# A change to a kernel

A Trainium2 kernel in raw Bass. Each change is traced through the code before it is run; then its result is given, and at the end why.

## The inputs

From the reference program:

~~~python
kernel_name = 'mk_gps_d1_gnn_r8_d6d706'
~~~

The reference program's inputs, by name, type and shape:

~~~text
x: float32 [1250, 512]
src: int32 [21250]
dst: int32 [21250]
L0_gnn_W_l: float32 [512, 512]
L0_gnn_b_l: float32 [512]
L0_gnn_W_r: float32 [512, 512]
L0_gnn_gamma: float32 [512]
L0_gnn_beta: float32 [512]
L0_mix_qkv_weight: float32 [1536, 512]
L0_mix_proj_weight: float32 [512, 512]
L0_mix_proj_bias: float32 [512]
L0_ffn_Wq: float32 [2048, 512]
L0_ffn_bq: float32 [2048]
L0_ffn_ln_g: float32 [256]
L0_ffn_ln_b: float32 [256]
L0_ffn_keys0: float32 [256, 128]
L0_ffn_keys1: float32 [256, 128]
L0_ffn_expert_down: float32 [65536, 512]
L0_ffn_expert_up: float32 [65536, 512]
~~~

## The kernel

This version passes the check below. Parts that the changes do not touch are left out, as marked.

~~~python
from contextlib import ExitStack
import concourse.bass as bass
from concourse import mybir
def build(nc, x, src, dst, W_l, b_l, W_r, gamma, beta, qkv_w, proj_w, proj_b,
          Wq, bq, ln_g, ln_b, keys0, keys1, e_down, e_up, out):
    dt = mybir.dt
    F32, F16, BF16, I32, U32, I16 = dt.float32, dt.float16, dt.bfloat16, dt.int32, dt.uint32, dt.int16
    ALU = mybir.AluOpType
    ACT = mybir.ActivationFunctionType
    AX = mybir.AxisListType
    ds = bass.ds
    N, D = x.shape
    T = 125
    NT = N // T
    KC = D // 128
    E = src.shape[0]
    NC = E // T
    CH = NC // 2
    AB = 418
    AW = 3 * AB
    EPS = 1e-5
    EPS_DEN = 1e-15
    H, QD = 8, 256
    TK = 16
    NK = keys0.shape[0]
    ROWS = [TK // (i + 1) for i in range(TK)]
    OFF = [sum(ROWS[:i]) for i in range(TK)]
    C = sum(ROWS)
    PAIRS = ((0, 1), (1, 2), (2, 3), (3, 4), (4, 5), (5, 8), (8, 16))
    GC = 4
    GROUPS_MAX = -(-NC // GC)
    RING = 2
    LO, HI = 64, 8
    TP = 126
    CODE = 512
    WSCALE = 1024.0
    LOWEST = -3.0e38
    LEAST_NORM = 1e-12
    ctx = ExitStack()
    with ctx:
        def sb(name, shape, dtype=F32):
            return ctx.enter_context(nc.sbuf_tensor(name, shape, dtype))
        def sem(name):
            return ctx.enter_context(nc.semaphore(name))
        ps = ctx.enter_context(nc.psum_tensor("ps", [128, 8, 512], F32))
# ... lines 46 to 48 left out
        projT = sb("projT", [128, KC, D])
# ... lines 50 to 53 left out
        P = arena[0:T, 0:5120].rearrange("p (t d) -> p t d", d=D)
        R = arena[0:T, 5120:10240].rearrange("p (t d) -> p t d", d=D)
        qT = arena[:, 10240:15240].rearrange("p (g n) -> p g n", n=N)
# ... lines 57 to 59 left out
        kS = arena[0:T, 20360:20872]
        vS = arena[0:T, 20872:21384]
        bl_bc = arena[0:T, 21384:21896]
        pb_bc = arena[0:T, 21896:22408]
        Mb = arena[:, 22408:22920].rearrange("p (g c) -> p g c", g=4)
        Kb = arena[:, 22920:23432].rearrange("p (g c) -> p g c", g=4)
# ... lines 66 to 107 left out
        AT = side[0:T, 2 * AW:2 * AW + NT * T].rearrange("p (s t) -> p s t", s=NT)
# ... lines 109 to 124 left out
        den = xnT[:, 0, :, :]
        pin = xnT[:, 1, :, :]
# ... lines 127 to 143 left out
        GT = hT1[:, :, :]
# ... lines 145 to 150 left out
        norms = ps[0:T, 6, 488:504]
        scores_seen, sums_open, kv_closed, gelu_open, bq_split, Wq_centered, ssq_ready = map(
            sem, "scores_seen sums_open kv_closed gelu_open bq_split Wq_centered ssq_ready".split())
        kss_ready, krs_ready, var1_ready, rstd1_ready, yvar_ready, yrstd_ready, qvar_ready, qrstd_ready, nvar_ready, \
            nrstd_ready = map(sem, ("kss_ready krs_ready var1_ready rstd1_ready yvar_ready yrstd_ready qvar_ready "
                                    "qrstd_ready nvar_ready nrstd_ready").split())
        x_loaded, edges_loaded, small_loaded, keys_loaded, up_loaded, bq_loaded = map(
            sem, "x_loaded edges_loaded small_loaded keys_loaded up_loaded bq_loaded".split())
        stage_loaded = [sem(f"stage_loaded{b}") for b in range(5)]
        pool_step, consts_ready, pad_ready, iotas_ready = map(sem, "pool_step consts_ready pad_ready iotas_ready".split())
        prep_tr, prep_act, prep_dve = map(sem, "prep_tr prep_act prep_dve".split())
        edge_cast, edge_tr, ecol_ready, ends_ready, ends_tr, bounds_ready, window_ready, window_tr, ends_out, x0_loaded = map(
            sem, "edge_cast edge_tr ecol_ready ends_ready ends_tr bounds_ready window_ready window_tr ends_out "
                 "x0_loaded".split())
        keys_normed, keys_tr, knT_ready, bq_ready = map(sem, "keys_normed keys_tr knT_ready bq_ready".split())
        dve_step = sem("dve_step")
        xn_ready, xh_ready, xs_ready, xnT_ps, hT_ps, xnT_ready, hT_ready = map(
            sem, "xn_ready xh_ready xs_ready xnT_ps hT_ps xnT_ready hT_ready".split())
        mm_ready, p_out, r_out, k_out, v_out, q_out, kv_done = map(
            sem, "mm_ready p_out r_out k_out v_out q_out kv_done".split())
        attn_ready = sem("attn_ready")
        onehots_free, onehots_ready, A_ready, A_out, AT_ps, AT_act, agg_ready, nd_ready, den_out, pin_ready, \
            proj_ready, x1_ready, mean_out, proj_out, degree_ready, pads_ready = map(sem, (
                "onehots_free onehots_ready A_ready A_out AT_ps AT_act agg_ready nd_ready den_out pin_ready "
                "proj_ready x1_ready mean_out proj_out degree_ready pads_ready").split())
        y_ready, yT_ps, yT_ready, inner_ps, gelu_ready, q_ps, qstat_ready, qh_ready, tr_ps, vT_ready, v2_ready, \
            nrm_ps, nrm_out, s_ps, sc_ready, topk_done = map(sem, (
                "y_ready yT_ps yT_ready inner_ps gelu_ready q_ps qstat_ready qh_ready tr_ps vT_ready v2_ready nrm_ps "
                "nrm_out s_ps sc_ready topk_done").split())
        topif_ready, ci_ready, cirep_ready, exp_in, exp_out, w_ready, wT_ps, wh_ready, onehot3, W_ps, W0_ready, \
            G_ready, out_ps, res_ready, stored, back_done = map(sem, (
                "topif_ready ci_ready cirep_ready exp_in exp_out w_ready wT_ps wh_ready onehot3 W_ps W0_ready G_ready "
                "out_ps res_ready stored back_done").split())
        def rows(w, g):
            return w[512 * g:512 * (g + 1), :].rearrange("(o p) d -> p o d", p=128)
        GROUPS = [(rows(qkv_w, g), qkvT[:, :, 512 * g:512 * (g + 1)]) for g in range(3)]
        GROUPS += [(rows(W_l, 0), WlT), (rows(W_r, 0), WrT), (rows(proj_w, 0), projT)]
        EARLY = len(GROUPS)
        GROUPS += [(rows(Wq, g), WqT[:, :, 512 * g:512 * (g + 1)]) for g in range(4)]
        GROUPS += [(rows(e_down, 0), downT)]
        PREP_BANK = [0, 1, 3, 4]
        BUFFERS = [stage[:, 0, :, :], stage[:, 1, :, :], arena[:, 10240:12288].rearrange("p (o d) -> p o d", o=4),
                   arena[:, 12288:14336].rearrange("p (o d) -> p o d", o=4),
                   side[:, 0:2048].rearrange("p (o d) -> p o d", o=4)]
        BUFFER_OF = [0, 1, 2, 3, 0, 1, 0, 1, 4, 0, 1]
        def loads(g):
            return BUFFER_OF[:g + 1].count(BUFFER_OF[g])
        FROM_ONE = [
# ... lines 199 to 203 left out
        def iterations(eng, prologue, iteration):
            prologue()
            iteration(0, None, 1, 2)
            with eng.Fori(1, NT - 2) as i:
                iteration(i, i - 1, i + 1, i + 2)
            iteration(NT - 2, NT - 3, NT - 1, None)
            iteration(NT - 1, NT - 2, None, None)
        def tiles(eng, iteration, last):
            iteration(0, None, None)
            iteration(1, 0, None)
            with eng.Fori(2, NT) as m:
                iteration(m, m - 1, m - 2)
            last()
# ... lines 217 to 223 left out
            def load(g):
                if loads(g) > 1:
                    before = max(e for e in range(g) if BUFFER_OF[e] == BUFFER_OF[g])
                    sp.wait_ge(prep_tr, 4 * (before + 1))
                b = BUFFER_OF[g]
                sp.dma_start(BUFFERS[b], GROUPS[g][0]).then_inc(stage_loaded[b], 16)
# ... lines 230 to 248 left out
        def _(pool):
            steps = [0]
            def step(ins):
                steps[0] += 1
                ins.then_inc(pool_step, 1)
                pool.wait_ge(pool_step, steps[0])
            def iota(ap, pattern, base=0, per_partition=0):
                step(nc.gpsimd.iota(ap, pattern=pattern, base=base, channel_multiplier=per_partition,
                                    allow_small_or_imprecise_dtypes=True))
# ... lines 258 to 271 left out
            def rsqrt(ap, ready):
                nc.gpsimd.tensor_tensor(ap, ap, minus_half[0:ap.shape[0], 0:ap.shape[1]], ALU.pow).then_inc(ready, 1)
            pool.wait_ge(small_loaded, 16 * 6)
            def iteration1(i):
                for u in range(2):
                    pool.wait_ge(var1_ready, i * 2 + (u + 1))
                    rsqrt(rs[:, u:u + 1], rstd1_ready)
                pool.wait_ge(xn_ready, i + 1)
                pool.sem_inc(sums_open, 1)
                nc.gpsimd.tensor_tensor(xs[:, ds(i, 1), :], xs[:, ds(i, 1), :], xn.unsqueeze(1), ALU.add)\
                    .then_inc(pad_ready, 1)
                pool.wait_ge(pad_ready, i + 1)
                pool.sem_inc(sums_open, 1)
                nc.gpsimd.tensor_tensor(xs[:, ds(i, 1), :], xs[:, ds(i, 1), :], pb_bc.unsqueeze(1), ALU.add)\
                    .then_inc(xs_ready, 1)
# ... lines 287 to 295 left out
            def stats(n, j):
                a = slice(2 * j, 2 * j + 2)
                pool.wait_ge(ssq_ready, n * 8 + (2 * j + 2))
                pool.sem_inc(sums_open, 1)
                nc.gpsimd.tensor_scalar(rs[:, a], ssq[:, a], EPS, None, ALU.add).then_inc(qvar_ready, 1)
                pool.wait_ge(qvar_ready, n * 4 + (j + 1))
                rsqrt(rs[:, a], qstat_ready)
            def squares(n, j):
                pool.wait_ge(vT_ready, n * 4 + (j + 2))
                pool.wait_ge(nrm_ps, n * 4 + (j + 1))
                nc.gpsimd.tensor_tensor(v2, vT, vT, ALU.mult).then_inc(v2_ready, 1)
            def inverse_norms(n):
                pool.wait_ge(nvar_ready, n + 1)
                rsqrt(nrm[:, :], nrstd_ready)
            def index_sums(i):
                pool.wait_ge(topif_ready, i + 1)
                a, b = topif[:, 0, :, :], topif[:, 1, :, :]
                for i0, i1 in PAIRS:
                    n, m = ROWS[i0], i1 - i0
                    o = ci[:, :, OFF[i0]:OFF[i0] + m * n].rearrange("p h (i j) -> p h i j", j=n)
                    last = nc.gpsimd.tensor_tensor(
                        o, a[:, :, i0:i1].unsqueeze(3).to_broadcast([T, H, m, n]),
                        b[:, :, 0:n].unsqueeze(2).to_broadcast([T, H, m, n]), ALU.add)
                last.then_inc(ci_ready, 1)
            def prologue():
                stats(0, 0)
                stats(0, 1)
                squares(0, 0)
                stats(0, 2)
                squares(0, 1)
                stats(0, 3)
                squares(0, 2)
                squares(0, 3)
                inverse_norms(0)
            def iteration(i, p, n, n2):
                if n is not None:
                    stats(n, 0)
                    stats(n, 1)
                    squares(n, 0)
                    stats(n, 2)
                    squares(n, 1)
                index_sums(i)
                if n is not None:
                    stats(n, 3)
                    squares(n, 2)
                    squares(n, 3)
                    inverse_norms(n)
            iterations(pool, prologue, iteration)
        @block.scalar
        def _(act):
            for dst_ap, src_ap in ((cols[:, 0:4], gamma.rearrange("(c p) -> p c", p=128)),
# ... lines 347 to 356 left out
            def prep(g):
                for o in (1, 3):
                    act.wait_ge(prep_tr, 4 * g + o + 1)
                    nc.scalar.activation(GROUPS[g][1][:, :, 128 * o:128 * o + 128],
                                         ps[:, PREP_BANK[o], :].rearrange("p (k q) -> p k q", k=KC), ACT.Copy)\
                        .then_inc(prep_act, 1)
# ... lines 363 to 365 left out
            def transposed(i, u):
                act.wait_ge(hT_ps, i + 2)
                for k in range(KC):
                    nc.scalar.activation(hT[u][:, k, :], ps[:, 1, T * k:T * k + T], ACT.Identity,
                                         scale=gcol[:, k:k + 1], bias=bcol[:, k:k + 1])\
                        .then_inc(hT_ready, 1)
            def iteration1(i, u, more=True):
                act.wait_ge(mm_ready, i * 5 + 1)
                nc.scalar.activation(P[:, ds(i, 1), :], ps[0:T, 2:3, :], ACT.Copy).then_inc(p_out, 1)
                act.wait_ge(mm_ready, i * 5 + 3)
                act.wait_ge(kv_done, i + 1)
                nc.scalar.activation(kS, ps[0:T, 4, :], ACT.Relu).then_inc(k_out, 1)
                if more:
                    transposed(i + 1, 1 - u)
                act.wait_ge(mm_ready, i * 5 + 5)
                nc.scalar.activation(qT[:, :, ds(i * T, T)],
                                     ps[:, 3, 0:4 * T].rearrange("p (g t) -> p g t", g=4), ACT.Relu)\
                    .then_inc(q_out, 1)
            transposed(0, 0)
            with act.Fori(0, NT // 2 - 1) as i2:
                for u in range(2):
                    iteration1(i2 * 2 + u, u)
            iteration1(NT - 2, 0)
            iteration1(NT - 1, 1, False)
            for g in range(EARLY, len(GROUPS)):
                prep(g)
            def mean_and_projection(p):
                act.wait_ge(agg_ready, p + 2)
                act.wait_ge(degree_ready, p + 2)
                act.wait_ge(x1_ready, p + 1)
                nc.scalar.activation(meanS, ps[0:T, 7, :], ACT.Identity, scale=cnt[:, 1:2]).then_inc(mean_out, 1)
                act.wait_ge(proj_ready, p + 2)
                nc.scalar.activation(projS, ps[0:T, 5, :], ACT.Copy).then_inc(proj_out, 1)
            def counts_out(m, b):
                act.wait_ge(AT_ps, m * 3 + (b + 2))
                n = min(4, NT - 4 * b)
                nc.scalar.activation(AT[:, 4 * b:4 * b + n, :],
                                     ps[0:T, 3 + b % 2, 0:n * T].rearrange("p (s t) -> p s t", s=n), ACT.Copy)\
                    .then_inc(AT_act, 1)
            def iteration2(m, p, q):
                act.wait_ge(A_ready, m + 1)
                act.wait_ge(AT_ps, m * 3 + 1)
                act.wait_ge(degree_ready, m + 1)
                nc.scalar.activation(As[:, :].rearrange("p (b a) -> p b a", b=3), ps[0:T, 0:3, 0:AB], ACT.Copy,
                                     accum_out=cnt[:, 0:1]).then_inc(A_out, 1)
                if p is not None:
                    mean_and_projection(p)
                counts_out(m, 0)
                counts_out(m, 1)
                act.wait_ge(nd_ready, m + 1)
                act.wait_ge(pin_ready, m + 1)
                nc.scalar.activation(den, ps[:, 6, 0:4 * T].rearrange("p (g t) -> p g t", g=4), ACT.Copy,
                                     bias=EPS_DEN).then_inc(den_out, 1)
                counts_out(m, 2)
            tiles(act, iteration2, lambda: mean_and_projection(NT - 1))
            def queries_in(n):
                act.wait_ge(yT_ps, n + 1)
                nc.scalar.activation(yT, ps[:, 2, 0:4 * T].rearrange("p (k t) -> p k t", k=KC), ACT.Copy)\
                    .then_inc(yT_ready, 1)
            def square(n, j):
                act.wait_ge(q_ps, n * 4 + (j + 1))
                for h in (2 * j, 2 * j + 1):
                    nc.scalar.activation(qh[:, QD * h:QD * h + QD], ps[0:T, j % 2, QD * (h % 2):QD * (h % 2) + QD],
                                         ACT.Square, scale=QD ** -0.5, accum_out=ssq[:, h:h + 1])\
                        .then_inc(ssq_ready, 1)
            def normalize(n, j):
                act.wait_ge(qstat_ready, n * 4 + (j + 1))
                for h in (2 * j, 2 * j + 1):
                    nc.scalar.activation(qh[:, QD * h:QD * h + QD], ps[0:T, j % 2, QD * (h % 2):QD * (h % 2) + QD],
                                         ACT.Identity, scale=rs[:, h:h + 1]).then_inc(qh_ready, 1)
            def affine(n, j):
                act.wait_ge(tr_ps, n * 4 + (j + 1))
                act.wait_ge(s_ps, n * 8 + (2 * j + 1))
                act.wait_ge(v2_ready, n * 4 + (j + 1))
                for f in range(2):
                    last = nc.scalar.activation(
                        vT[:, f, :, :], ps[:, 2, 2 * T * f:2 * T * f + 2 * T].rearrange("p (h t) -> p h t", h=2),
                        ACT.Identity, scale=lgc[:, f:f + 1], bias=lbc[:, f:f + 1])
                last.then_inc(vT_ready, 1)
            def scores_out(n, j, cur):
                for h in (2 * j, 2 * j + 1):
                    if cur is not None:
                        act.wait_ge(topk_done, cur * 8 + (h + 1))
                    act.wait_ge(s_ps, n * 8 + (h + 2))
                    nc.scalar.activation(sc[:, h, :, :],
                                         ps[0:T, 3 + h % 2, :].rearrange("p (f e) -> p f e", f=2), ACT.Copy)\
                        .then_inc(sc_ready, 1)
            def activate(n, p):
                if p is not None:
                    act.wait_ge(G_ready, n)
                act.wait_ge(inner_ps, n + 1)
                act.sem_inc(gelu_open, 1)
                nc.scalar.activation(gelu2[:, ds(n % 2, 1), :], ps[:, 7:8, 0:4 * T], ACT.Gelu)\
                    .then_inc(gelu_ready, 1)
            def spread_codes(i, q):
                if q == 0:
                    act.wait_ge(ci_ready, i + 1)
                a = slice(2 * q, 2 * q + 2)
                nc.scalar.activation(cirep[:, a, :, :], ci[:, a, :].unsqueeze(3).to_broadcast([T, 2, C, TK]), ACT.Copy)\
                    .then_inc(cirep_ready, 1)
            def expert_weights_out(p):
                for b in range(2):
                    act.wait_ge(W_ps, p * 2 + (b + 1))
                    c = min(64, T - 64 * b)
                    nc.scalar.activation(W0[:, 64 * b:64 * b + c, :],
                                         ps[:, 5 + b, 0:8 * c].rearrange("p (t j) -> p t j", j=8)[:, :, 0:4],
                                         ACT.Copy, scale=1.0 / WSCALE).then_inc(W0_ready, 1)
            def finish(p):
                act.wait_ge(out_ps, p + 1)
                act.wait_ge(stored, p * 16 + 1)
                nc.scalar.activation(res[:, :], ps[0:T, 7, :], ACT.Copy).then_inc(res_ready, 1)
            def exponentials(i):
                act.wait_ge(exp_in, i + 1)
                nc.scalar.activation(fs[:, :, :], fs[:, :, :], ACT.Exp).then_inc(exp_out, 1)
            def scores(n, cur, p):
                affine(n, 0)
                scores_out(n, 0, cur)
                square(n, 2)
                affine(n, 1)
                normalize(n, 2)
                if p is not None:
                    finish(p)
                scores_out(n, 1, cur)
                square(n, 3)
                affine(n, 2)
                if cur is not None:
                    spread_codes(cur, 0)
                    spread_codes(cur, 1)
                normalize(n, 3)
                if cur is not None:
                    spread_codes(cur, 2)
                    spread_codes(cur, 3)
                scores_out(n, 2, cur)
                affine(n, 3)
                activate(n, p)
                if cur is not None:
                    exponentials(cur)
                scores_out(n, 3, cur)
            def prologue():
                queries_in(0)
                square(0, 0)
                square(0, 1)
                normalize(0, 0)
                normalize(0, 1)
                scores(0, None, None)
                queries_in(1)
                square(1, 0)
                square(1, 1)
            def iteration(i, p, n, n2):
# ... lines 515 to 531 left out
                act.wait_ge(wT_ps, i + 1)
                nc.scalar.activation(wh16[:, 0:T], ps[:, 7, 0:T], ACT.Copy, scale=WSCALE).then_inc(wh_ready, 1)
                if n2 is not None:
                    square(n2, 0)
# ... lines 536 to 540 left out
        def _(dve):
            def prep(g):
                for o in (0, 2):
                    dve.wait_ge(prep_tr, 4 * g + o + 1)
                    nc.vector.tensor_copy(GROUPS[g][1][:, :, 128 * o:128 * o + 128],
                                          ps[:, PREP_BANK[o], :].rearrange("p (k q) -> p k q", k=KC))\
                        .then_inc(prep_dve, 1)
            steps = [0]
            def step(ins):
                steps[0] += 1
                ins.then_inc(dve_step, 1)
                dve.wait_ge(dve_step, steps[0])
            def clear_steps(n):
                dve.wait_ge(dve_step, n)
                dve.sem_clear(dve_step)
# ... lines 556 to 562 left out
            nc.vector.tensor_copy(ecol[:, 0:2 * NC], ps[0:T, 7, 0:2 * NC])\
                .then_inc(ecol_ready, 1)
            nc.vector.memset(ecol[:, 2 * NC:2 * NC + GC - 1], -1.0).then_inc(pads_ready, 1)
            dve.wait_ge(ends_tr, 1)
            nc.vector.tensor_copy(ends_row, ps[0:NT, 6, 0:2 * NC].rearrange("p (s c) -> p s c", s=2))\
# ... lines 568 to 572 left out
            def both_norms(i):
# ... lines 574 to 583 left out
                nc.vector.tensor_scalar(xn, xs[:, ds(i, 1), :].rearrange("p a d -> p (a d)"), mv[:, 0, 0:1],
                                        rs[:, 0:1], ALU.subtract, ALU.mult).then_inc(xn_ready, 1)
                dve.wait_ge(xn_ready, i + 1)
                nc.vector.bn_stats(bn[:, 1, :], xn).then_inc(dve_step, 1)
# ... lines 588 to 597 left out
            def transposed(i, u):
                dve.wait_ge(xnT_ps, i + 2)
                nc.vector.tensor_copy(xnT[:, u, :, :], ps[:, 0, 0:4 * T].rearrange("p (k t) -> p k t", k=KC))\
                    .then_inc(xnT_ready, 1)
            def iteration1(i, u, more=True):
                if more:
                    both_norms(i + 1)
                dve.wait_ge(mm_ready, i * 5 + 2)
                nc.vector.tensor_tensor(R[:, ds(i, 1), :], ps[0:T, 3:4, :], bl_bc.unsqueeze(1), ALU.add)\
                    .then_inc(r_out, 1)
                dve.wait_ge(kv_done, i + 1)
                if more:
                    transposed(i + 1, 1 - u)
                dve.wait_ge(mm_ready, i * 5 + 4)
                nc.vector.tensor_copy(vS, ps[0:T, 2, :]).then_inc(v_out, 1)
            dve.wait_ge(x0_loaded, 16)
            both_norms(0)
# ... lines 615 to 629 left out
            nc.vector.tensor_tensor(keysN[:, :, :], keys_raw[:, :, :], kss[:, :].unsqueeze(2).to_broadcast([128, 4, 128]),
                                    ALU.mult).then_inc(keys_normed, 1)
            dve.wait_ge(ends_out, 1)
            nc.vector.tensor_scalar(ov, ends_row[:, 1, :], tile_lo, None, ALU.is_ge)
# ... lines 634 to 654 left out
            dve.wait_ge(keys_tr, 1)
            nc.vector.tensor_copy(knT[:, :, :], ps[:, 7, :].rearrange("p (f e) -> p f e", f=2)).then_inc(knT_ready, 1)
            dve.wait_ge(kv_closed, 1)
            nc.vector.tensor_tensor(Mb[:, :, :], ps[:, 5, :].rearrange("p (g c) -> p g c", g=4),
# ... lines 659 to 678 left out
            dve.wait_ge(p_out, NT)
            dve.wait_ge(pads_ready, 1)
            def onehots(m):
                first = dve.value_load(bounds[0:1, 0, ds(m, 1)], min_val=0, max_val=NC)
                groups = dve.value_load(bounds[0:1, 1, ds(m, 1)], min_val=0, max_val=GROUPS_MAX)
                before = dve.value_load(bounds[0:1, 2, ds(m, 1)], min_val=0, max_val=GROUPS_MAX * NT)
                with dve.Fori(0, groups) as n:
                    k = before + n
                    slot = k % RING
                    dve.wait_ge(onehots_free, k + 1)
                    for u in range(GC):
                        nc.vector.tensor_scalar(S1[:, ds(slot, 1), u, :].rearrange("p a n -> p (a n)"), iotaN[0:T, :],
                                                ecol[:, ds(first + n * GC + u, 1)], None, ALU.is_equal)
                        last = nc.vector.tensor_scalar(D1[:, ds(slot, 1), u, 0:T].rearrange("p a n -> p (a n)"),
                                                       iotaN[0:T, ds(m * T, T)], ecol[:, ds(first + n * GC + (u + NC), 1)],
                                                       None, ALU.is_equal)
                    last.then_inc(onehots_ready, 1)
            def attend(p):
                dve.wait_ge(A_out, p + 2)
                dve.wait_ge(mean_out, p + 1)
                nc.vector.tensor_scalar(cnt[:, 1:2], cnt[:, 0:1], 1.0, None, ALU.max).then_inc(dve_step, 1)
                dve.wait_ge(dve_step, 1)
                nc.vector.reciprocal(cnt[:, 1:2], cnt[:, 1:2]).then_inc(degree_ready, 1)
                dve.wait_ge(den_out, p + 1)
                nc.vector.reciprocal(den, den).then_inc(dve_step, 1)
                dve.wait_ge(dve_step, 2)
                nc.vector.tensor_tensor(pin, ps[:, 5, 0:4 * T].rearrange("p (g t) -> p g t", g=4), den, ALU.mult)\
                    .then_inc(pin_ready, 1)
            def sum_up(q, k=2):
                dve.wait_ge(mean_out, q + 2)
                nc.vector.tensor_tensor(gnn[:, :].unsqueeze(1), meanS.unsqueeze(1), R[:, ds(q, 1), :], ALU.add)\
                    .then_inc(dve_step, 1)
                dve.wait_ge(dve_step, k + 1)
                nc.vector.scalar_tensor_tensor(out=gnn[:, :].unsqueeze(1), in0=gnn[:, :].unsqueeze(1), scalar=0.0,
                                               in1=xs[:, ds(q, 1), :], op0=ALU.max, op1=ALU.add).then_inc(dve_step, 1)
                dve.wait_ge(dve_step, k + 2)
                dve.wait_ge(proj_out, q + 2)
                nc.vector.tensor_tensor(xs[:, ds(q, 1), :], gnn[:, :].unsqueeze(1), projS.unsqueeze(1), ALU.add)\
                    .then_inc(x1_ready, 1)
                dve.wait_ge(x1_ready, q + 2)
                dve.sem_inc(scores_seen, 1)
                nc.vector.bn_stats(bn[:, 0, :], xs[:, ds(q, 1), :].rearrange("p a d -> p (a d)")).then_inc(dve_step, 1)
                dve.wait_ge(dve_step, k + 3)
                nc.vector.bn_aggr(mv[:, 0, :], bn[:, 0, :]).then_inc(dve_step, 1)
                dve.wait_ge(dve_step, k + 4)
                nc.vector.tensor_scalar(x1rstd[:, ds(q, 1)], mv[:, 0, 1:2], EPS, None, ALU.add)
                nc.vector.tensor_copy(x1mean[:, ds(q, 1)], mv[:, 0, 0:1]).then_inc(yvar_ready, 1)
            def iteration2(m, p, q):
                onehots(m)
                if p is not None:
                    attend(p)
                if q is not None:
                    sum_up(q)
                if p is not None and q is None:
                    dve.wait_ge(prep_act, 2 * len(GROUPS))
                    dve.wait_ge(prep_dve, 2 * len(GROUPS))
                    nc.vector.tensor_reduce(wmean[:, :, :], WqT.rearrange("p k (h e) -> p k h e", h=H), AX.X, ALU.add)\
                        .then_inc(dve_step, 1)
                    dve.wait_ge(dve_step, 3)
                    nc.vector.tensor_scalar(wmean[:, :, :], wmean[:, :, :], 1.0 / QD, None, ALU.mult)\
                        .then_inc(dve_step, 1)
                    clear_steps(4)
                elif p is not None:
                    clear_steps(6)
            def center_weights(ks):
                w = WqT.rearrange("p k (h e) -> p k h e", h=H)
                for k in ks:
                    last = nc.vector.tensor_tensor(w[:, k, :, :], w[:, k, :, :],
                                                   wmean[:, k, :].unsqueeze(2).to_broadcast([128, H, QD]), ALU.subtract)
                last.then_inc(Wq_centered, 1)
            def norm_x1(n, first=False):
                if not first:
                    dve.wait_ge(yT_ps, n)
                nc.vector.tensor_scalar(y, xs[:, ds(n, 1), :].rearrange("p a d -> p (a d)"), x1mean[:, ds(n, 1)],
                                        x1rstd[:, ds(n, 1)], ALU.subtract, ALU.mult).then_inc(y_ready, 1)
            def last_tiles():
                sum_up(NT - 2, 0)
                clear_steps(4)
                center_weights((0, 1))
                attend(NT - 1)
                clear_steps(2)
                center_weights((2, 3))
                dve.wait_ge(yrstd_ready, 1)
                norm_x1(0, True)
                sum_up(NT - 1, 0)
                clear_steps(4)
            tiles(dve, iteration2, last_tiles)
            count = [0]
            def done(ins):
                count[0] += 1
                ins.then_inc(dve_step, 1)
                return count[0]
            def need(k):
                dve.wait_ge(dve_step, k)
# ... lines 773 to 787 left out
            def sort_scores(i, h):
                dve.wait_ge(sc_ready, i * H + (h + 2))
                dve.sem_inc(scores_seen, 1)
                two_rounds([(sc[:, h, f, :], sc2[:, f, :], top[:, f, h, :], topi[:, f, h, :]) for f in range(2)])\
                    .then_inc(topk_done, 1)
            def norms_out(n):
                dve.wait_ge(nrm_ps, n * 4 + 5)
                nc.vector.tensor_scalar(nrm[:, :], norms, LEAST_NORM ** 2, None, ALU.max).then_inc(nvar_ready, 1)
            def pair_and_weigh(i, n, n2):
# ... lines 797 to 843 left out
                nc.vector.tensor_tensor(fs, fs, esum[:, :].unsqueeze(2).to_broadcast([T, H, TK]),
                                        ALU.mult).then_inc(w_ready, 1)
                if n is not None:
                    norms_out(n)
# ... lines 848 to 872 left out
            def apply_weights(p):
# ... lines 874 to 882 left out
                nc.vector.tensor_tensor(GT, W0.rearrange("p t j -> p j t"),
                                        gelu2[:, ds(p % 2, 1), :].rearrange("p a (j t) -> p (a j) t", t=T),
                                        ALU.mult).then_inc(G_ready, 1)
            def prologue():
                done(nc.vector.tensor_copy(iotaL, iotaN[:, 0:LO].unsqueeze(2).to_broadcast([128, LO, TP])))
# ... lines 888 to 902 left out
            def iteration(i, p, n, n2):
                for h in range(1, H):
                    if p is not None:
                        sort_scores(i, h)
                    if p is not None and h == 4:
                        apply_weights(p)
                pair_and_weigh(i, n, n2)
                clear_steps(count[0])
                count[0] = 0
# ... lines 912 to 914 left out
        def _(pe):
            def prep(g):
                b = BUFFER_OF[g]
                pe.wait_ge(stage_loaded[b], 16 * loads(g))
                for o in range(4):
                    if g > 0:
                        pe.wait_ge(prep_act if o % 2 else prep_dve, 2 * g + o // 2 - 1)
                    for k in range(KC):
                        last = nc.tensor.transpose(ps[:, PREP_BANK[o], 128 * k:128 * k + 128],
                                                   BUFFERS[b][:, o, 128 * k:128 * k + 128], ident[:, :])
                    last.then_inc(prep_tr, 1)
# ... lines 926 to 955 left out
            def product(bank, lhs, w):
                for k in range(KC):
                    last = nc.tensor.matmul(ps[0:T, bank, :], lhs[:, k, :], w[:, k, :],
                                            start=(k == 0), stop=(k == KC - 1))
                last.then_inc(mm_ready, 1)
            def iteration1(i, u, more=True):
                pe.wait_ge(hT_ready, i * 4 + 5)
                pe.wait_ge(v_out, i + 1)
                product(2, hT[u], WlT)
                pe.wait_ge(q_out, i + 1)
                product(3, hT[u], WrT)
                pe.wait_ge(xnT_ready, i + 2)
                pe.wait_ge(k_out, i + 1)
                product(4, xnT[:, u, :, :], qkvT[:, :, 512:1024])
                if more:
                    transposes(i + 1)
                pe.wait_ge(p_out, i + 1)
                product(2, xnT[:, u, :, :], qkvT[:, :, 1024:1536])
                pe.wait_ge(r_out, i + 1)
                for g in range(4):
                    for k in range(KC):
                        last = nc.tensor.matmul(ps[:, 3, T * g:T * g + T], qkvT[:, k, 128 * g:128 * g + 128],
                                                xnT[:, u, k, :], start=(k == 0), stop=(k == KC - 1))
                last.then_inc(mm_ready, 1)
                pe.wait_ge(k_out, i + 2)
                pe.wait_ge(v_out, i + 2)
                for g in range(4):
                    c = slice(128 * g, 128 * g + 128)
                    nc.tensor.matmul(ps[:, 5, c], kS[:, c], vS[:, c], start=False, stop=False,
                                     skip_group_check=True)
                    last = nc.tensor.matmul(ps[:, 6, g:g + 1], kS[:, c], ones[0:T, :], start=False, stop=False,
                                            skip_group_check=True)
                last.then_inc(kv_done, 1)
            transposes(0)
            with pe.Fori(0, NT // 2 - 1) as i2:
                for u in range(2):
                    iteration1(i2 * 2 + u, u)
            iteration1(NT - 2, 0)
            iteration1(NT - 1, 1, False)
            pe.wait_ge(keys_normed, 1)
            pe.wait_ge(ecol_ready, 1)
# ... lines 997 to 1002 left out
            last.then_inc(window_tr, 1)
            nc.tensor.matmul(ps[:, 5, :], zero16[:, 0:128], zero16[:, :], start=False, stop=True)
            nc.tensor.matmul(ps[:, 6, 0:4], zero16[:, 0:128], zero16[:, 0:4], start=False, stop=True).then_inc(kv_closed, 1)
            pe.wait_ge(q_out, NT + 1)
            pe.wait_ge(k_out, NT + 1)
            for g in range(EARLY, len(GROUPS)):
                prep(g)
            pe.wait_ge(attn_ready, 2)
            pe.wait_ge(prep_act, 2 * len(GROUPS))
            pe.wait_ge(prep_dve, 2 * len(GROUPS))
            pe.wait_ge(q_out, NT + 1)
            pe.wait_ge(bounds_ready, 1)
            pe.sem_inc(onehots_free, RING)
            def counts(m):
                pe.wait_ge(A_out, m + 1)
                for b in range(3):
                    nc.tensor.matmul(ps[0:T, b, 0:AB], zero16[0:1, 0:T], zero16[0:1, 0:AB], start=True, stop=False)
                groups = pe.value_load(bounds[0:1, 1, ds(m, 1)], min_val=0, max_val=GROUPS_MAX)
                before = pe.value_load(bounds[0:1, 2, ds(m, 1)], min_val=0, max_val=GROUPS_MAX * NT)
                with pe.Fori(0, groups) as n:
                    k = before + n
                    slot = k % RING
                    pe.wait_ge(onehots_ready, k + 1)
                    for u in range(GC):
                        d_ap = D1[:, ds(slot, 1), u, 0:T].rearrange("p a n -> p (a n)")
                        for b in range(3):
                            last = nc.tensor.matmul(ps[0:T, b, 0:AB], d_ap,
                                                    S1[:, ds(slot, 1), u, AB * b:AB * b + AB].rearrange("p a n -> p (a n)"),
                                                    start=False, stop=False, skip_group_check=True)
                    last.then_inc(onehots_free, 1)
                for b in range(3):
                    last = nc.tensor.matmul(ps[0:T, b, 0:AB], zero16[0:1, 0:T], zero16[0:1, 0:AB], start=False, stop=True)
                last.then_inc(A_ready, 1)
            def aggregate(p):
                pe.wait_ge(AT_act, p * 3 + 4)
                pe.wait_ge(mean_out, p + 1)
                for s in range(NT):
                    last = nc.tensor.matmul(ps[0:T, 7, :], AT[:, s, :], P[:, s, :], start=(s == 0),
                                            stop=(s == NT - 1))
                last.then_inc(agg_ready, 1)
            def project(p):
                pe.wait_ge(pin_ready, p + 2)
                for g in range(4):
                    last = nc.tensor.matmul(ps[0:T, 5, :], pin[:, g, :], projT[:, g, :], start=(g == 0),
                                            stop=(g == 3))
                last.then_inc(proj_ready, 1)
            def transpose_counts(m, b):
                if b == 0:
                    pe.wait_ge(A_out, m + 2)
                    pe.wait_ge(AT_act, m * 3 + 1)
                elif b == 2:
                    pe.wait_ge(AT_act, m * 3 + 2)
                for s in range(4 * b, min(4 * b + 4, NT)):
                    last = nc.tensor.transpose(ps[0:T, 3 + b % 2, T * (s % 4):T * (s % 4) + T],
                                               As[:, T * s:T * s + T], ident[0:T, 0:T])
                last.then_inc(AT_ps, 1)
            def attention(m):
                pe.wait_ge(proj_out, m + 1)
                for g in range(4):
                    q_ap = qT[:, g, ds(m * T, T)]
                    nc.tensor.matmul(ps[:, 5, T * g:T * g + T], Mb[:, g, :], q_ap, start=True, stop=True)
                    last = nc.tensor.matmul(ps[:, 6, T * g:T * g + T], Kb[:, g, :], q_ap, start=True, stop=True)
                last.then_inc(nd_ready, 1)
            def iteration2(m, p, q):
                counts(m)
                if p is not None:
                    aggregate(p)
                    project(p)
                transpose_counts(m, 0)
                transpose_counts(m, 1)
                attention(m)
                transpose_counts(m, 2)
            def last_tile():
                aggregate(NT - 1)
                project(NT - 1)
            tiles(pe, iteration2, last_tile)
            pe.wait_ge(knT_ready, 1)
            pe.wait_ge(bq_ready, 48)
            pe.wait_ge(Wq_centered, 1)
            pe.wait_ge(up_loaded, 16)
            def queries(n, j):
                pe.wait_ge(qh_ready, n * 8 + max(2 * j - 2, 0) + 1)
                for k in range(KC):
                    nc.tensor.matmul(ps[0:T, j % 2, :], yT[:, k, :], WqT[:, k, 512 * j:512 * j + 512],
                                     start=(k == 0), stop=False)
                nc.tensor.matmul(ps[0:T, j % 2, :], onesb[:, :], bq3[:, 512 * j:512 * j + 512], start=False,
                                 stop=True).then_inc(q_ps, 1)
            def transpose_y(n):
                pe.wait_ge(y_ready, n + 1)
                pe.wait_ge(vT_ready, n * 4 + 1)
                for k in range(KC):
                    last = nc.tensor.transpose(ps[:, 2, T * k:T * k + T], y[:, 128 * k:128 * k + 128],
                                               ident[0:T, 0:T])
                last.then_inc(yT_ps, 1)
            def head(n):
                pe.wait_ge(yT_ready, n + 1)
                queries(n, 0)
                queries(n, 1)
            def transpose_queries(n, j):
                pe.wait_ge(qh_ready, n * 8 + (2 * j + 3))
                pe.wait_ge(vT_ready, n * 4 + (j + 1))
                for f in range(2):
                    for h in range(2):
                        c0 = QD * (2 * j + h) + 128 * f
                        last = nc.tensor.transpose(ps[:, 2, T * (2 * f + h):T * (2 * f + h) + T],
                                                   qh[:, c0:c0 + 128], ident[0:T, 0:T])
                last.then_inc(tr_ps, 1)
            def scores(n, j):
                pe.wait_ge(vT_ready, n * 4 + (j + 2))
                for h in range(2):
                    hh = 2 * j + h
                    pe.wait_ge(sc_ready, n * 8 + (max(hh - 1, 0) + 1))
                    for f in range(2):
                        last = nc.tensor.matmul(ps[0:T, 3 + h, NK * f:NK * f + NK], vT[:, f, h, :], knT[:, f, :],
                                                start=True, stop=True)
                    last.then_inc(s_ps, 1)
            def query_norms(n, j):
                pe.wait_ge(v2_ready, n * 4 + (j + 2))
                for h in range(2):
                    for f in range(2):
                        c = H * f + 2 * j + h
                        last = nc.tensor.matmul(norms[:, c:c + 1], v2[:, f, h, :], ones[:, :], start=True,
                                                stop=True)
                last.then_inc(nrm_ps, 1)
            def inner(n, cur, p):
                if p is not None:
                    pe.wait_ge(res_ready, n)
                elif cur is not None:
                    pe.wait_ge(gelu_ready, n)
                for b in range(4):
                    for k in range(KC):
                        last = nc.tensor.matmul(ps[:, 7, T * b:T * b + T], downT[:, k, 128 * b:128 * b + 128],
                                                yT[:, k, :], start=(k == 0), stop=(k == KC - 1))
                last.then_inc(inner_ps, 1)
            def body(n, cur, p):
                transpose_queries(n, 0)
                queries(n, 2)
# ... lines 1140 to 1158 left out
            def expert_weights(p):
                pe.wait_ge(onehot3, p * 2 + 1)
                pe.wait_ge(G_ready, p + 1)
                for t in range(T):
                    if t == 64:
                        pe.wait_ge(onehot3, p * 2 + 2)
                    for g in range(2):
                        last = nc.tensor.matmul(ps[64 * g:64 * g + 64, 5 + t // 64, 8 * (t % 64):8 * (t % 64) + 8],
                                                Lh[:, :, t], Hh[:, 0:2, g:HI:2, t], start=True, stop=True)
                    if t == 63 or t == T - 1:
                        last.then_inc(W_ps, 1)
            def output(p):
                pe.wait_ge(G_ready, p + 2)
                for j in range(4):
                    nc.tensor.matmul(ps[0:T, 7, :], GT[:, j, :], up[:, j, :], start=(j == 0), stop=False)
                nc.tensor.matmul(ps[0:T, 7, :], ident[0:T, 0:T], xs[:, ds(p, 1), :].rearrange("p a d -> p (a d)"),
                                 start=False, stop=True).then_inc(out_ps, 1)
            def prologue():
                transpose_y(0)
                head(0)
                body(0, None, None)
                transpose_y(1)
                head(1)
# ... lines 1182 to 1203 left out
_INS = ["x", "src", "dst", "L0_gnn_W_l", "L0_gnn_b_l", "L0_gnn_W_r", "L0_gnn_gamma", "L0_gnn_beta",
        "L0_mix_qkv_weight", "L0_mix_proj_weight", "L0_mix_proj_bias", "L0_ffn_Wq", "L0_ffn_bq", "L0_ffn_ln_g",
        "L0_ffn_ln_b", "L0_ffn_keys0", "L0_ffn_keys1", "L0_ffn_expert_down", "L0_ffn_expert_up"]
def kernel(**inputs):
# ... lines 1208 to 1213 left out
    for name in _INS:
        a = _np.ascontiguousarray(inputs[name])
        arrays[f"in_{name}"] = a
        args.append(nc.dram_tensor(f"in_{name}", a.shape, _mybir.dt.from_np(a.dtype), kind="ExternalInput").ap())
    args.append(nc.dram_tensor("out", inputs["x"].shape, _mybir.dt.float32, kind="ExternalOutput").ap())
# ... lines 1219 to 1222 left out
~~~

## The check

Each version is built for the chip and then run in the instruction-level simulator with its race detector on. The run must end, and the outputs must be finite and agree with the reference within bounds. A version can fail by a data race, a semaphore race, a deadlock, NaN or inf, wrong values, a read of memory that it has not written, or a refusal by the build. The simulator fills memory that was never written with NaN and refuses most reads of bytes that still belong to an earlier tile.

## Change 1, to the kernel above

~~~diff
--- before.py
+++ after.py
@@ -169,10 +169,12 @@
         mm_ready, p_out, r_out, k_out, v_out, q_out, kv_done = map(
             sem, "mm_ready p_out r_out k_out v_out q_out kv_done".split())
         attn_ready = sem("attn_ready")
-        onehots_free, onehots_ready, A_ready, A_out, AT_ps, AT_act, agg_ready, nd_ready, den_out, pin_ready, \
-            proj_ready, x1_ready, mean_out, proj_out, degree_ready, pads_ready = map(sem, (
-                "onehots_free onehots_ready A_ready A_out AT_ps AT_act agg_ready nd_ready den_out pin_ready "
-                "proj_ready x1_ready mean_out proj_out degree_ready pads_ready").split())
+        onehots_free, onehots_ready, A_ready, A_out, AT_ps, AT_act, agg_ready, den_ps, den_out, pin_ready, \
+            proj_ready, x1_ready, mean_out, proj_out, degree_ready, pads_ready, mixed_ps, \
+            mixed_ready = map(sem, (
+                "onehots_free onehots_ready A_ready A_out AT_ps AT_act agg_ready den_ps den_out pin_ready "
+                "proj_ready x1_ready mean_out proj_out degree_ready pads_ready mixed_ps "
+                "mixed_ready").split())
         y_ready, yT_ps, yT_ready, inner_ps, gelu_ready, q_ps, qstat_ready, qh_ready, tr_ps, vT_ready, v2_ready, \
             nrm_ps, nrm_out, s_ps, sc_ready, topk_done = map(sem, (
                 "y_ready yT_ps yT_ready inner_ps gelu_ready q_ps qstat_ready qh_ready tr_ps vT_ready v2_ready nrm_ps "
@@ -332,9 +334,13 @@
                     stats(n, 0)
                     stats(n, 1)
                     squares(n, 0)
+                if p is None:
+                    index_sums(i)
+                if n is not None:
                     stats(n, 2)
                     squares(n, 1)
-                index_sums(i)
+                if p is not None:
+                    index_sums(i)
                 if n is not None:
                     stats(n, 3)
                     squares(n, 2)
@@ -389,6 +395,8 @@
             iteration1(NT - 1, 1, False)
             for g in range(EARLY, len(GROUPS)):
                 prep(g)
+            act.wait_ge(mixed_ps, 1)
+            nc.scalar.activation(projT[:, :, :], ps[:, 4:8, :], ACT.Copy).then_inc(mixed_ready, 1)
             def mean_and_projection(p):
                 act.wait_ge(agg_ready, p + 2)
                 act.wait_ge(degree_ready, p + 2)
@@ -412,7 +420,7 @@
                     mean_and_projection(p)
                 counts_out(m, 0)
                 counts_out(m, 1)
-                act.wait_ge(nd_ready, m + 1)
+                act.wait_ge(den_ps, m + 1)
                 act.wait_ge(pin_ready, m + 1)
                 nc.scalar.activation(den, ps[:, 6, 0:4 * T].rearrange("p (g t) -> p g t", g=4), ACT.Copy,
                                      bias=EPS_DEN).then_inc(den_out, 1)
@@ -480,6 +488,9 @@
             def scores(n, cur, p):
                 affine(n, 0)
                 scores_out(n, 0, cur)
+                if p is None and cur is not None:
+                    for q in range(4):
+                        spread_codes(cur, q)
                 square(n, 2)
                 affine(n, 1)
                 normalize(n, 2)
@@ -488,11 +499,11 @@
                 scores_out(n, 1, cur)
                 square(n, 3)
                 affine(n, 2)
-                if cur is not None:
+                if p is not None:
                     spread_codes(cur, 0)
                     spread_codes(cur, 1)
                 normalize(n, 3)
-                if cur is not None:
+                if p is not None:
                     spread_codes(cur, 2)
                     spread_codes(cur, 3)
                 scores_out(n, 2, cur)
@@ -702,7 +713,7 @@
                 dve.wait_ge(den_out, p + 1)
                 nc.vector.reciprocal(den, den).then_inc(dve_step, 1)
                 dve.wait_ge(dve_step, 2)
-                nc.vector.tensor_tensor(pin, ps[:, 5, 0:4 * T].rearrange("p (g t) -> p g t", g=4), den, ALU.mult)\
+                nc.vector.tensor_tensor(pin, qT[:, :, ds(p * T, T)], den, ALU.mult)\
                     .then_inc(pin_ready, 1)
             def sum_up(q, k=2):
                 dve.wait_ge(mean_out, q + 2)
@@ -981,7 +992,7 @@
                 pe.wait_ge(v_out, i + 2)
                 for g in range(4):
                     c = slice(128 * g, 128 * g + 128)
-                    nc.tensor.matmul(ps[:, 5, c], kS[:, c], vS[:, c], start=False, stop=False,
+                    nc.tensor.matmul(ps[:, 5, c], vS[:, c], kS[:, c], start=False, stop=False,
                                      skip_group_check=True)
                     last = nc.tensor.matmul(ps[:, 6, g:g + 1], kS[:, c], ones[0:T, :], start=False, stop=False,
                                             skip_group_check=True)
@@ -1013,6 +1024,10 @@
             pe.wait_ge(q_out, NT + 1)
             pe.wait_ge(bounds_ready, 1)
             pe.sem_inc(onehots_free, RING)
+            pe.wait_ge(knT_ready, 1)
+            for g in range(4):
+                last = nc.tensor.matmul(ps[:, 4 + g, :], Mb[:, g, :], projT[:, g, :], start=True, stop=True)
+            last.then_inc(mixed_ps, 1)
             def counts(m):
                 pe.wait_ge(A_out, m + 1)
                 for b in range(3):
@@ -1042,6 +1057,7 @@
                 last.then_inc(agg_ready, 1)
             def project(p):
                 pe.wait_ge(pin_ready, p + 2)
+                pe.wait_ge(proj_out, p + 1)
                 for g in range(4):
                     last = nc.tensor.matmul(ps[0:T, 5, :], pin[:, g, :], projT[:, g, :], start=(g == 0),
                                             stop=(g == 3))
@@ -1056,21 +1072,21 @@
                     last = nc.tensor.transpose(ps[0:T, 3 + b % 2, T * (s % 4):T * (s % 4) + T],
                                                As[:, T * s:T * s + T], ident[0:T, 0:T])
                 last.then_inc(AT_ps, 1)
-            def attention(m):
-                pe.wait_ge(proj_out, m + 1)
+            def denominators(m):
                 for g in range(4):
-                    q_ap = qT[:, g, ds(m * T, T)]
-                    nc.tensor.matmul(ps[:, 5, T * g:T * g + T], Mb[:, g, :], q_ap, start=True, stop=True)
-                    last = nc.tensor.matmul(ps[:, 6, T * g:T * g + T], Kb[:, g, :], q_ap, start=True, stop=True)
-                last.then_inc(nd_ready, 1)
+                    last = nc.tensor.matmul(ps[:, 6, T * g:T * g + T], Kb[:, g, :], qT[:, g, ds(m * T, T)],
+                                            start=True, stop=True)
+                last.then_inc(den_ps, 1)
             def iteration2(m, p, q):
                 counts(m)
                 if p is not None:
                     aggregate(p)
                     project(p)
+                if p is None:
+                    pe.wait_ge(mixed_ready, 1)
                 transpose_counts(m, 0)
                 transpose_counts(m, 1)
-                attention(m)
+                denominators(m)
                 transpose_counts(m, 2)
             def last_tile():
                 aggregate(NT - 1)
~~~

### Trace

1. Hunks in order.
 - Semaphores: `nd_ready` becomes `den_ps`; `mixed_ps` and `mixed_ready` are new.
 - Pool `iteration`: `index_sums(i)` moves ahead of `stats(n, 2)` when `p is None`.
 - ACT after the preps: wait `mixed_ps`, copy `ps[:, 4:8, :]` into `projT`, increment `mixed_ready`.
 - ACT `iteration2`: waits `den_ps` instead of `nd_ready`.
 - ACT `scores`: the four `spread_codes` move after `scores_out(n, 0, cur)` when `p is None and cur is not None`.
 - DVE `attend`: `pin` takes `qT` instead of bank 5.
 - PE `iteration1`: `kS` and `vS` swap roles into bank 5.
 - PE before `counts`: wait `knT_ready`, four matmuls into banks 4..7, increment `mixed_ps`.
 - PE `project`: new wait on `proj_out, p + 1`.
 - PE `attention` becomes `denominators`: bank 6 only, the `proj_out, m + 1` wait gone. Iteration 0 waits `mixed_ready`.

2. Names and counts. Every printed use of `nd_ready` is replaced. The old wait `m + 1` met by one increment per tile means it started at 0, so it needed no preset in `FROM_ONE`; `den_ps` has the same counting. `mixed_ps` and `mixed_ready` each get one increment and waits of 1. Roughly 115 semaphores are below the 256 on the core that the Trainium skill's overview gives, of which some are reserved.

3. Does the algebra hold? A matmul gives lhsT.T @ rhs. Bank 5 now holds V^T K, rows v, columns k. DVE masks it into `Mb`; the mask operand is on a left-out line, and a per-head block mask would be symmetric. The new matmul with lhsT `Mb[:, g, :]` and rhs `projT[:, g, :]` gives mixed[k, d] = sum over v of M[v, k] * proj[v, d]. `project` then sums pin[k, t] * mixed[k, d] with pin = q / den. The old value was sum over v of (sum over k of K^T V[k, v] q[k]) / den[v] * proj[v, d]. The two agree when den is equal for all channels of a head, which the K-sum block matrix `Kb` gives: each column of a head sums the same q * ksum. A head with all-zero q gives 0 * 1e15 = 0, still finite.

4. Shapes and operands. lhsT is [128, 128], rhs [128, 512], output one full bank of 512 fp32. The ACT copy reads 128 x 4 x 512 into `projT` [128, 4, 512], all written by the four matmuls. A copy across several banks is a form already used by `ps[0:T, 0:3, 0:AB]`, and the ACT engine may read PSUM. `projT` defaults to F32. The `pin` operation has `qT[:, :, ds(p * T, T)]` and `den`, both [128, 4, 125] in SBUF from partition 0; the same start quadrant avoids the held/hang case of the Trainium skill's VectorE page.

5. Who still uses banks 4..7 when PE writes the mixed product? Bank 4 is PREP_BANK[3], read by ACT; PE waited `prep_act, 2 * len(GROUPS)`. Banks 5 and 6 were read for `Mb` and `Kb`; `attn_ready, 2` precedes. Bank 6 also held the ends transposes, copied by DVE before the bounds, and `bounds_ready` is waited on. Bank 7 held the edge transposes (`ecol_ready` waited) and the key transposes, copied by DVE under `knT_ready`; the new wait covers that one. The window transposes' bank is on left-out lines, though its reader is upstream of the bounds.

6. Could PE overwrite banks 4..7 while ACT is copying them? After `mixed_ps`, PE runs `counts(0)`: banks 0, 1, 2 only. Then `if p is None: pe.wait_ge(mixed_ready, 1)` comes before `transpose_counts(0, 0)` and (0, 1), which use banks 3 and 4, and `denominators(0)`, bank 6. Banks 5 and 7 are first written in iteration 1. DVE in that stretch runs `onehots`, whose printed lines touch no PSUM. The overlap question closes with that wait.

7. `projT` in place. PE reads it, `mixed_ps` orders the ACT write after, and `mixed_ready` orders PE's `project` reads after that. The earlier DVE prep write is ordered through PE's `prep_dve` wait.

8. Is there a start-up cycle? ACT waits `mixed_ps`; PE needs preps, bounds and keys, none of which printed lines make depend on ACT's phase 2. ACT formerly stopped at `A_ready, 1` at this point, which needs the same PE waits but for the new one on `knT_ready`. PE's `counts(0)` waits A_out 1, met by the preset implied by the `m + 2` waits.

9. Bank 5 in phase 2 now has only `project` writing and ACT's `projS` copy reading. `project(0)` waits proj_out 1, the preset; `project(1)` waits 2, after tile 0's copy; `project(NT - 1)` waits NT, met by ACT's `mean_and_projection(NT - 2)`. With p=5, the value 6 comes from tile 4's copy in ACT iteration 5, before PE iteration 6. Neither a collision nor a deadlock follows.

10. Did the removed `proj_out, m + 1` wait guard bank 6? `denominators(m)` overwrites what ACT read for `den` of m-1. PE's `project(m - 1)` waited pin_ready m+1, which follows `den_out` of m-1 on DVE. For m=0 the reader is the mixed copy, closed in step 6.

11. `pin` and `den`. DVE writes pin(p) after `den_out, p + 1`, after `den_ps` p+1, which PE issues after `project(p - 1)`; the TensorE page says matmuls complete in program order. ACT's rewrite of `den` still waits `pin_ready, m + 1`. `qT` data: `q_out, NT + 1` on PE, then `den_ps`, then `den_out`, reaches DVE.

12. DVE now reads tile NT-1 of `qT` in `attend(NT - 1)`, later than PE used to. Could some phase-3 load or write land on arena columns 10240..15240 first? The early stage buffers there are groups 2 and 3, consumed before `qT`. Other aliases and the sp loads are left out; no printed line writes there in that interval.

13. Index reorder at tile 0. ACT does `affine(1, 0)`, `scores_out(1, 0, 0)`, then spreads, waiting ci_ready 1. Pool passes `stats(1, 0)`, `stats(1, 1)` and `squares(1, 0)`, whose vT_ready 6 is that affine, then `index_sums(0)` waits topif_ready 1. DVE skips the h=1..7 sorts when `p is None` and enters `pair_and_weigh(0, ...)`, partly left out. If it sorts head 0 of tile 1 first, sc_ready 10 comes from `scores_out(1, 0)`, already issued. Pool's `stats(1, 2)` needs `square(1, 2)`, which ACT issues after the spreads; Pool was moved to match, so no cycle appears. Had Pool kept the old order, it would have blocked.

14. Middle trips keep both old orders: `p is not None` places the spreads and `index_sums` as before. In the prologue, cur and p are both None, so nothing is spread, as before. The spread total stays four per tile.

15. Weighing: the riskiest new access is the ACT copy of banks 4..7, closed by `pe.wait_ge(mixed_ready, 1)`; next is bank 5 reuse, closed by `pe.wait_ge(proj_out, p + 1)`. The residual risk is in left-out aliases of `qT` and in `pair_and_weigh`. The forecast is that the version passes.

Verdict before the run: it passes the check (chance of passing: 87 in 100).

### Result

The version passed the check.

## Why change 1 passed

A near version deadlocked:

~~~text
DeadlockException: Deadlock detected!
simulate(): machine quiescent with 25 timeline(s) still parked — deadlock:
  core 0 I-2290: parked on SemWait { wait: SyncWait { sync_type: semaphore, id: 201, ant_name: Some("cirep_ready"), wait_mode: sem_ge_imm, wait_value: Some(2), wait_reg: None }, receive_overhead_ns: 7 }
  core 0 I-257: parked on SemWait { wait: SyncWait { sync_type: semaphore, id: 106, ant_name: Some("ssq_ready"), wait_mode: sem_ge_imm, wait_value: Some(14), wait_reg: None }, receive_overhead_ns: 8 }
[cut]
~~~

From that version to this one:

~~~diff
--- before.py
+++ after.py
@@ -335,7 +335,11 @@
                     stats(n, 1)
                     squares(n, 0)
+                if p is None:
+                    index_sums(i)
+                if n is not None:
                     stats(n, 2)
                     squares(n, 1)
-                index_sums(i)
+                if p is not None:
+                    index_sums(i)
                 if n is not None:
                     stats(n, 3)
~~~

The easiest place to break was the start of the steady phase, tile 0, where `p is None` and `cur` is 0. ACT now runs `spread_codes(cur, q)` before `square(n, 2)`, and its first spread executes `act.wait_ge(ci_ready, i + 1)`. Pool must therefore issue `index_sums(0)` before anything that needs `square(1, 2)`. The added `if p is None:` with `index_sums(i)` ahead of `stats(n, 2)` does that.

The near version left `index_sums(i)` behind `stats(n, 2)`. Its wait is `n * 8 + (2 * j + 2)`, which for n=1, j=2 is 14, the `ssq_ready` value of I-257. Tile 0 gives 8 squares, and `square(1, 0)` and `square(1, 1)` give 4, so the count stops at 12. `square(1, 2)` sits on ACT behind the spread waiting for `ci_ready` 1, and that increment sits on Pool behind the 14. The message also shows a waiter for `cirep_ready` 2, which the blocked spreads raise. ACT's own parked wait is likely in the cut part.

The rule comes from the code: each engine's stream waits in order, so a producer may not stand behind a wait that needs its consumer's later work. Later tiles keep the old order on both engines. The mixed product is separately closed by `pe.wait_ge(mixed_ready, 1)` before banks 4 and 6 are rewritten.

The trace in hindsight. The forecast was right. Step 13 decided it: it found that `stats(1, 2)` needs `square(1, 2)` and that the old Pool order "would have blocked", which the near version's run confirms. Its values recount: `vT_ready` 6, `sc_ready` 10, `ci_ready` 1. Steps 6 and 9 closed the bank reuse with the right lines and counts.

Step 3 rested on the left-out mask operands of `Mb` and on `Kb`; the pass settles the values for the checked inputs. Steps 2, 8 and 9 inferred presets from wait values, since `FROM_ONE` is left out. Steps 5, 12 and 13 left the window transposes' bank, the arena aliases and `pair_and_weigh` open; the pass settles these in the simulator, while a chip run is not run.

To carry over. When work that waits on another engine is moved earlier in one engine's stream, list what the moved wait now holds back, and check that the other engine issues the awaited producer before any wait on those held instructions, separately for the first trip.
